# A change to a kernel

A Trainium2 kernel in raw Bass. Each change is traced through the code before it is run; then its result is given, and at the end why.

## The inputs

From the reference program:

~~~python
kernel_name = 'mk_gnn_ffn_d1_gnn_r8_6a5747'
~~~

The reference program's inputs, by name, type and shape:

~~~text
x: float32 [1250, 512]
src: int32 [41250]
dst: int32 [41250]
edge_attr_128: float32 [41250, 128]
L0_gnn_W1: float32 [512, 640]
L0_gnn_b1: float32 [512]
L0_gnn_W2: float32 [512, 512]
L0_gnn_b2: float32 [512]
L0_gnn_W_ih: float32 [1536, 512]
L0_gnn_W_hh: float32 [1536, 512]
L0_gnn_b_ih: float32 [1536]
L0_gnn_b_hh: float32 [1536]
L0_gnn_gamma: float32 [512]
L0_gnn_beta: float32 [512]
L0_gnn_run_mean: float32 [512]
L0_gnn_run_var: float32 [512]
L0_ffn_Wq: float32 [512, 512]
L0_ffn_Wgate: float32 [512, 4]
L0_ffn_Wk: float32 [512, 512]
L0_ffn_Wv: float32 [512, 512]
L0_ffn_Wb: float32 [512, 8]
L0_ffn_Wa: float32 [512, 8]
L0_ffn_A_log: float32 [8]
L0_ffn_dt_bias: float32 [8]
L0_ffn_Wg: float32 [512, 512]
L0_ffn_o_norm_weight: float32 [64]
L0_ffn_Wo: float32 [512, 512]
~~~

## The kernel

This version passes the check below. Parts that the changes do not touch are left out, as marked.

~~~python
from contextlib import ExitStack
import numpy as np
import concourse.bass as bass
from concourse import mybir
F32 = mybir.dt.float32
I32 = mybir.dt.int32
ALU = mybir.AluOpType
ACT = mybir.ActivationFunctionType
AX = mybir.AxisListType
RMAX = bass.bass_isa.ReduceOp.max
N = 1250
D = 512
KC = D // 128
TP = 125
NT = N // TP
E = 41250
ED = 128
ET = E // TP
GT = 5
G = ET // GT
BODY = 2 * GT
RB = 5
AHEAD = 4
NB = ET // BODY
W = 32
NPAD = N + W
C = 32
NC = 40
# ... lines 29 to 31 left out
DK = 64
X = 4
SG = 2 * X
# ... lines 35 to 37 left out
LOG_TERMS = 10
G_FLOOR = -200.0
# ... lines 40 to 46 stand in the diff
    def __init__(self, eng, sem):
        self.eng, self.sem, self.n = eng, sem, 0
    def did(self, ins):
        ins.then_inc(self.sem, 1)
# ... lines 51 to 57 left out
def build(nc, io):
    with ExitStack() as ctx:
# ... lines 60 to 63 left out
        psum = ctx.enter_context(nc.psum_tensor("psum", [128, 8, 512], F32))
        ident = sb("ident", [128, 128])
# ... lines 66 to 68 left out
        accT = sb("accT", [128, KC + 1, NPAD])
# ... lines 70 to 81 left out
            return out
        a = carve([("w2", 128, KC * D), ("w1h", 128, KC * D), ("rlx", 128, (BODY - KC) * D), ("w1e", 128, D), ("b1", TP, D),
# ... lines 84 to 90 stand in the diff
        pg = a["pg"].rearrange("p (s n) -> p s n", s=BODY)
        rl = arena[0:TP, KC * D:(KC + BODY) * D].rearrange("p (s n) -> p s n", s=BODY)
# ... lines 93 to 99 stand in the diff
        whh = bo["whh"].rearrange("p (k n) -> p k n", k=KC)
        aggT = bo["aggT"].rearrange("p (k n) -> p k n", k=KC)
        accf = accT[:, :, :].rearrange("p c n -> p (c n)")
        vec = accf[0:TP, 0:10 * D]
# ... lines 104 to 116 left out
        wreg = arena[:, 4 * NC * 2 * C:4 * NC * 2 * C + 8192]
        gw = wreg[:, 0:NC * 24].rearrange("p (c n) -> p c n", c=NC)
        dec = wreg[:, 6144:6144 + 1600]
        Gam, bDC, wGam = (dec[:, k * 320:(k + 1) * 320].rearrange("p (c n) -> p c n", c=NC) for k in range(3))
        GamC = dec[:, 960:1600].rearrange("p (s c n) -> p s c n", s=2, c=NC)
# ... lines 122 to 133 stand in the diff
        rg = [x.rearrange("p (g i) -> p g i", g=SG) for x in (take(dbuf, 0, 256), take(accf, 5120, 256))]
        wd = [x.rearrange("p (e i) -> p e i", e=X) for x in (take(dbuf, 256, 128), take(accf, 5376, 128))]
        ex = [x.rearrange("p (g i) -> p g i", g=SG) for x in (take(dbuf, 384, 256), take(accf, 5504, 256))]
        kkm = take(dbuf, 640, 128).rearrange("p (h q i) -> p h q i", h=2, q=2)
        at1 = take(dbuf, 768, 256).rearrange("p (g i) -> p g i", g=SG)
        kqc = [take(dbuf, 1024 + 256 * q, 256).rearrange("p (h n) -> p h n", h=4) for q in range(2)]
# ... lines 140 to 157 stand in the diff
        coreT = accf[:, 0:KC * NTOK].rearrange("p (k n) -> p k n", k=KC)
        rt, at_ = {}, 2048
        for name, shape in (("mx", [TT]), ("lg", [TT, X]), ("p", [TT, X]), ("gt", [TT, X, X]), ("eq", [TT, X, X])):
            n = int(np.prod(shape))
# ... lines 162 to 170 left out
        sq = [accf[:, k * D:(k + 1) * D] for k in range(2)]
        gwt = accf[:, 3072:3072 + TT * 96].rearrange("p (t h q g e) -> p t h q g e", t=TT, h=4, q=3, g=2)
        norms = accf[:, 4032:4032 + 2 * TT * H].rearrange("p (q t h) -> p q t h", q=2, t=TT)
        S = {n: sem(n) for n in (
# ... lines 175 to 187 stand in the diff
            eng.wait_ge(S["pass_ok"], 1)
            return eng.value_load(npass[0:1, 0:1], min_val=0, max_val=(N + W - 1) // W)
        @block.sync
        def _(sp):
# ... lines 192 to 194 left out
            sp.dma_start(dsti, io["dst_t"]).then_inc(S["ids_in"], 16)
            sp.dma_start(srci, io["src_t"]).then_inc(S["ids_in"], 16)
            sp.dma_start(w1h, io["w1h_T"].rearrange("(k p) n -> p k n", p=128)).then_inc(S["w1_in"], 16)
            sp.dma_start(a["w1e"], io["w1e_T"]).then_inc(S["w1_in"], 16)
            sp.dma_start(a["b1"], io["b1"].to_broadcast([TP, D])).then_inc(S["w1_in"], 16)
            sp.dma_start(w2, io["w2_T"].rearrange("(k p) n -> p k n", p=128)).then_inc(S["w1_in"], 16)
            for t in range(NT):
                sp.wait_ge(S["P_sb"], t + 1)
                sp.dma_start(P_dram[t * TP:(t + 1) * TP, :], pw[:, t % 2, :]).then_inc(S[f"P_out{t % 2}"], 16)
# ... lines 204 to 210 left out
            sp.dma_start(rows[:, :], io["b2"]).then_inc(S["wih_in"], 16)
            sp.dma_start(wih, io["wih_T"].rearrange("(k p) n -> p k n", p=128)).then_inc(S["wih_in"], 16)
            sp.wait_ge(S["out_d"], 1)
            sp.dma_start(whh, io["whh_T"].rearrange("(k p) n -> p k n", p=128)).then_inc(S["whh_in"], 16)
            sp.wait_ge(S["agg_sb"], 12)
            for k, name in enumerate(("b_ih", "b_hh")):
                sp.dma_start(vec[:, k * 3 * D:(k + 1) * 3 * D], io[name].to_broadcast([TP, 3 * D])).then_inc(S["vec_in"], 16)
            for k, name in enumerate(("gamma", "beta", "run_mean", "run_var")):
                sp.dma_start(vec[:, (6 + k) * D:(7 + k) * D], io[name].to_broadcast([TP, D])).then_inc(S["vec_in"], 16)
            sp.dma_start(wsm, io["wsm"].rearrange("(k p) n -> p k n", p=128)).then_inc(S["wsm_in"], 16)
            sp.dma_start(fixed[:, 0:MASK_COLS], io["cst"]).then_inc(S["cst_in"], 16)
            for name, n in (("alog", H), ("dtb", H), ("onorm", DK)):
                sp.dma_start(f[name], io[name].to_broadcast([128, n])).then_inc(S["cst_in"], 16)
            sp.dma_start(proj["wk"], io["wk"].rearrange("(k p) n -> p k n", p=128)).then_inc(S["wk_in"], 16)
            sp.wait_ge(S["gate_mm"], NT)
            sp.dma_start(proj["wq"], io["wq"].rearrange("(k p) n -> p k n", p=128)).then_inc(S["wq_in"], 16)
            sp.wait_ge(S["x1_ok"], NT)
# ... lines 228 to 234 stand in the diff
                if t >= 2:
# ... lines 236 to 242 stand in the diff
                sp.dma_start(GW_dram[:, t * 128:(t + 1) * 128, :].rearrange("h p n -> p h n"),
                             gwt[:, t].rearrange("p h q g e -> p h (q g e)")).then_inc(S["gw_st"], 16)
            sp.wait_ge(S["gw_st"], 16 * TT)
            sp.wait_ge(S["z_mm"], 2 * TT)
            for h in range(4):
                sp.dma_start(gw[32 * h:32 * h + 32], GW_dram[h].rearrange("(c i) n -> i c n", c=NC)).then_inc(S["gw_in"], 16)
            def systems_out(i, q):
                sp.wait_ge(S["lt_ok"], i * 2 + (q + 1))
# ... lines 251 to 257 stand in the diff
            def four_out(hf, g):
                for i in range(2):
                    for q in range(2):
                        systems_out(g * 2 + (hf * 2 * QG + i), q)
            def four_in(hf, g):
                for q in range(2):
                    sp.wait_ge(S[f"lt_st{q}"], g * 32 + (hf * 32 * QG + 48))
                sp.dma_start(systems[hf][:, bass.ds(g, 1)].rearrange("p q n i -> p (q n i)"),
                             L_dram[bass.ds(g * 128 + hf * QG * 128, 128), :]).then_inc(S[f"l_in{hf}"], 16)
# ... lines 267 to 278 left out
            def inverses_out(hf):
                sp.wait_ge(S["x_ok"], hf + 1)
                sp.dma_start(by_system(X_dram, hf), systems[hf].rearrange("p q n i -> p q (n i)")).then_inc(S["x_st"], 16)
                sp.wait_ge(S["x_st"], 16 * (hf + 1))
            inverses_out(0)
            for q in range(2):
                sp.wait_ge(S[f"kt_st{q}"], 16 * 8 * TT // 2)
# ... lines 286 to 346 stand in the diff
            sp.wait_ge(S["out_st0"], 16 * NT)
        @block.gpsimd
        def _(pool):
            st = Steps(pool, S["pool"])
            nc.gpsimd.iota(a["iota"].bitcast(I32), [[1, W]], base=0, channel_multiplier=0).then_inc(S["iota_ok"], 1)
            st.then(nc.gpsimd.memset(ident[:, :], 0.0))
            nc.gpsimd.memset(a["ones"], 1.0).then_inc(S["consts"], 1)
# ... lines 354 to 359 left out
            n = passes(pool)
            pool.wait_ge(S["P_out0"], 16 * (NT // 2))
# ... lines 362 to 379 stand in the diff
            nc.gpsimd.memset(accf[:, 5760:6272], 0.0).then_inc(S["zeros"], 1)
            pool.wait_ge(S["gw_in"], 16 * 4)
            with pool.Fori(0, NC // 2) as i:
                for q in range(2):
                    pool.wait_ge(S["w_mm"], i * 2 + (q + 1))
                    pool.sem_inc(S["gather_go"], 1)
                    gch = gw[:, bass.ds(i * 2 + q, 1), :].rearrange("p c n -> p (c n)")
                    nc.gpsimd.tensor_tensor(rg[q], gch[:, 0:SG][:, :, None].to_broadcast([128, SG, C]),
                                            f["le"][:, None, :].to_broadcast([128, SG, C]), ALU.mult).then_inc(S["rg_ok"], 1)
                    nc.gpsimd.tensor_tensor(wd[q], gch[:, 16:16 + X][:, :, None].to_broadcast([128, X, C]),
                                            f["eye"][:, None, :].to_broadcast([128, X, C]), ALU.mult).then_inc(S["rg_ok"], 1)
# ... lines 391 to 395 left out
            pool.wait_ge(S["x_st"], 16)
            nc.gpsimd.memset(accf[:, 0:6144], 0.0).then_inc(S["zeros"], 1)
            pool.wait_ge(S["gn_ok"], TT)
            def decay_state(c, hh):
                pool.wait_ge(S[f"s_ok{hh}"], c + 1)
                pool.sem_inc(S["gather_go"], 1)
# ... lines 402 to 427 stand in the diff
            nc.scalar.activation(rstd[:, :], rstd[:, :], ACT.Sqrt).then_inc(S["ln_std"], 1)
            act.sem_inc(S["pg_free"], BODY)
            n = passes(act)
            with act.Fori(0, n + 1) as p:
                def relu(i, k):
                    act.wait_ge(S["pre_add"], p * ET + i * BODY + (RB + k + 1))
                    act.wait_ge(S["relu_free"], p * ET + i * BODY + (k + 1))
                    nc.scalar.activation(rl[:, k, :], pg[:, k, :], ACT.Relu).then_inc(S["pg_free"], 1)
                def sums(i):
                    act.wait_ge(S["relu_free"], p * ET + i * BODY + 2 * BODY)
                    act.wait_ge(S["fold_mm"], p * NB + i + 1)
                    nc.scalar.activation(a["sums"], psum[:, 5, :], ACT.Copy).then_inc(S["sums_ok"], 1)
# ... lines 440 to 520 left out
            with act.Fori(0, NC // 2) as i:
                for q in range(2):
# ... lines 523 to 526 left out
                    nc.scalar.activation(ex[q], psum[:, 2 * q, 0:256].rearrange("p (g i) -> p g i", g=SG), ACT.Exp).then_inc(S["e_ok"], 1)
# ... lines 528 to 535 left out
                    nc.scalar.activation(gate[:, :, t * 128:(t + 1) * 128], psum[:, m_ % 4, :].rearrange("p (k n) -> p k n", k=KC), ACT.Silu)\
                        .then_inc(S["gt_ok"], 1)
# ... lines 538 to 578 stand in the diff
                act.wait_ge(S["cT_mm"], t + 1)
                nc.scalar.activation(coreT[:, :, t * 128:(t + 1) * 128], psum[:, t % 2, :].rearrange("p (k n) -> p k n", k=KC), ACT.Copy)\
                    .then_inc(S["cT_ok"], 1)
            for t in range(TT):
                act.wait_ge(S["cn_a"], t + 1)
                nc.scalar.activation(cstat[:, t, :], cstat[:, t, :], ACT.Sqrt).then_inc(S["cn_b"], 1)
# ... lines 585 to 588 left out
        def _(pe):
# ... lines 590 to 623 left out
                pe.wait_ge(S["pg_free"], tiles + (BODY + ks[-1] + 1))
# ... lines 625 to 631 left out
                nc.tensor.matmul(psum[W:W + 1, 6, 0:BODY * W], a["ones"], oh.rearrange("p g t w -> p (g t w)"),
                                 start=True, stop=True, skip_group_check=True).then_inc(S["deg_mm"], 1)
# ... lines 634 to 685 left out
            for t in range(NT):
# ... lines 687 to 689 left out
                rows_ = slice(t * TP, (t + 1) * TP)
# ... lines 691 to 753 left out
            with pe.Fori(0, NC // 2) as i:
                for q in range(2):
# ... lines 756 to 761 left out
                    for hp in range(4):
                        hh, s_ = hp // 2, hp % 2
# ... lines 764 to 780 left out
            pe.wait_ge(S["zeros"], 3)
            def from_state(c, q, hh):
                if hh == 0:
                    pe.wait_ge(S["kqs"], c + 1)
                pe.wait_ge(S[f"s_ok{hh}"], c + 1)
                pe.sem_inc(S["gather_go"], 1)
                for w_ in range(2):
                    for s_ in range(2):
                        for h2 in range(2):
                            at_ = 64 * s_ + 32 * (h2 ^ w_)
                            m = nc.tensor.matmul(psum[at_:at_ + 32, 4 * hh + w_, 0:256], kqs[q][64 * h2:64 * h2 + 64, 2 * hh + s_, w_, :],
# ... lines 792 to 800 stand in the diff
                pe.sem_inc(S["gather_go"], 1)
                for e in range(X):
# ... lines 803 to 871 stand in the diff
                    pe.wait_ge(S["cT_ok"], t - 1)
                for k in range(KC):
                    m = nc.tensor.transpose(psum[:, t % 2, k * 128:(k + 1) * 128], core[:, t, k * 128:(k + 1) * 128], ident[:, :])
                m.then_inc(S["cT_mm"], 1)
            core_T(0)
            for t in range(NT):
                if t + 1 < TT:
                    core_T(t + 1)
                pe.wait_ge(S["cT_ok"], t + 1)
                if t >= 2:
                    pe.wait_ge(S["out_ok"], t - 1)
# ... lines 883 to 885 left out
                m.then_inc(S["out_mm"], 1)
        @block.vector
        def _(v):
# ... lines 889 to 917 left out
            st.then(nc.vector.tensor_reduce(a["span"], a["high"], AX.X, ALU.max))
            st.then(nc.vector.tensor_copy(npass, a["span"]))
# ... lines 920 to 937 left out
            with v.Fori(0, n + 1) as p:
                PER_PASS = 4
                c0 = base_n + p * PER_PASS
# ... lines 941 to 948 left out
                chain(nc.vector.tensor_copy(a["span"], a["span"]), 4)
# ... lines 950 to 995 left out
            st = Steps(v, S["dve2"])
            v.wait_ge(S["acc_add"], n * G + (G + 2))
            v.sem_inc(S["out_d"], 1)
# ... lines 999 to 1001 left out
            nc.vector.tensor_scalar(rvar, rvar, BN_EPS, None, ALU.add).then_inc(S["bn_pre"], 1)
# ... lines 1003 to 1106 left out
            nc.vector.tensor_tensor(wGam, wGam, gw[:, :, 16:24], ALU.mult).then_inc(S["wgam_ok"], 1)
# ... lines 1108 to 1129 left out
                    nc.vector.tensor_tensor(ex[q], ex[q], bch[:, :, None].to_broadcast([128, SG, C]), ALU.mult).then_inc(S["dve2"], 1)
# ... lines 1131 to 1148 left out
            for hf in range(2):
                XT = systems[hf]
                for q in range(2):
                    v.wait_ge(S[f"at_st{q}"], 16 * NC // 2 + 16)
                v.wait_ge(S[f"l_in{hf}"], 16 * QG)
                st.then(nc.vector.memset(XT.rearrange("p q n i -> p q (n i)")[:, :, ::C + 1], 1.0))
                for j in range(1, C - 1):
# ... lines 1156 to 1159 left out
                    ins = nc.vector.tensor_tensor(XT[:, :, 0:j, j + 1:C], XT[:, :, 0:j, j + 1:C], pr, ALU.add)
                    if j < C - 2:
                        st.then(ins)
                    else:
                        ins.then_inc(S["x_ok"], 1)
            v.wait_ge(S["zeros"], 3)
# ... lines 1166 to 1203 stand in the diff
            def add_output(t):
                v.wait_ge(S["out_mm"], t + 1)
                nc.vector.tensor_tensor(xt[:, t, :], xt[:, t, :], psum[0:TP, 3 + t % 2, :], ALU.add).then_inc(S["out_ok"], 1)
            squares(0)
            for t in range(TT):
                if t + 1 < TT:
                    squares(t + 1)
                v.wait_ge(S["cn_b"], t + 1)
# ... lines 1212 to 1214 left out
                nc.vector.tensor_tensor(core[:, t, :].rearrange("p (k n) -> p k n", k=KC), core[:, t, :].rearrange("p (k n) -> p k n", k=KC),
                                        gate[:, :, t * 128:(t + 1) * 128], ALU.mult).then_inc(S["core_ok"], 1)
# ... lines 1217 to 1220 left out
def _constants():
# ... lines 1222 to 1225 left out
    h2 = p // 64
    parts = [
# ... lines 1228 to 1230 left out
        same,
        blk[:, None] == h2[None, :],
# ... lines 1233 to 1239 stand in the diff
    return np.ascontiguousarray(np.concatenate([x.astype(np.float32) for x in parts], 1))
def kernel(**inputs):
# ... lines 1242 to 1265 left out
    def heads(w, axis, order=order):
        shape = list(w.shape)
        shape[axis:axis + 1] = [H, shape[axis] // H]
        return c(np.take(w.reshape(shape), order, axis=axis).reshape(w.shape))
# ... lines 1270 to 1284 left out
~~~

## The check

Each version is built for the chip and then run in the instruction-level simulator with its race detector on. The run must end, and the outputs must be finite and agree with the reference within bounds. A version can fail by a data race, a semaphore race, a deadlock, NaN or inf, wrong values, a read of memory that it has not written, or a refusal by the build. The simulator fills memory that was never written with NaN and refuses most reads of bytes that still belong to an earlier tile.

## Change 1, to the kernel above

~~~diff
--- before.py
+++ after.py
@@ -40,7 +40,7 @@
 LN_EPS = 1e-5
 BN_EPS = 1e-5
 MASKS = (("gt", 128), ("leb", 128), ("lebx", 128), ("bd", 128), ("s0", 128), ("s1", 128), ("le", C), ("eye", C),
-         ("eye64", 64), ("mask2", 2 * C), ("lt4", X * X))
+         ("mask2", 2 * C), ("lt4", X * X))
 MASK_COLS = sum(n for _, n in MASKS)
 FIXED = MASK_COLS + 2 * H + DK + KC * 20
 class Steps:
@@ -84,7 +84,7 @@
                    ("ea", 128, 2 * GT * TP), ("pg", TP, BODY * D), ("sums", 128, D), ("fold", 128, 2 * W), ("deg", 1, 2 * W), ("oh", TP, 2 * GT * W),
                    ("pw", TP, 2 * D), ("rel", TP, ET), ("dstf", TP, ET), ("dsti", TP, ET), ("srci", TP, ET),
                    ("base", TP, G), ("high", TP, G), ("start", TP, G), ("starti", TP, G), ("iota", TP, W),
-                   ("ones", TP, 1), ("idx", TP, BODY), ("span", TP, 1), ("npass", TP, 1)])
+                   ("ones", TP, 1), ("span", TP, 1), ("npass", TP, 1)])
         w1h = a["w1h"].rearrange("p (k n) -> p k n", k=KC)
         w2 = a["w2"].rearrange("p (k n) -> p k n", k=KC)
         ea = a["ea"].rearrange("p (g n) -> p g n", g=2)
@@ -93,7 +93,7 @@
         oh = a["oh"].rearrange("p (g t w) -> p g t w", g=2, t=GT)
         pw = a["pw"].rearrange("p (s n) -> p s n", s=2)
         rel, dstf = a["rel"], a["dstf"]
-        dsti, srci, starti, idx, npass = (a[x].bitcast(I32) for x in ("dsti", "srci", "starti", "idx", "npass"))
+        dsti, srci, starti, npass = (a[x].bitcast(I32) for x in ("dsti", "srci", "starti", "npass"))
         bo = carve([("w2", 128, KC * D), ("whh", 128, KC * 3 * D), ("aggT", 128, KC * N), ("rz", TP, 2 * D),
                     ("hn", TP, D), ("in", TP, D), ("new", TP, D), ("gap", 128, 2688), ("wih", 128, KC * 3 * D)])
         wih = bo["wih"].rearrange("p (k n) -> p k n", k=KC)
@@ -122,12 +122,11 @@
         htf = ht[:, :, :].rearrange("p t n -> p (t n)")
         systems = [x[:, 0:QG * C * C].rearrange("p (q n i) -> p q n i", q=QG, n=C) for x in (accf, htf)]
         Prod = dbuf[:, 1024:1024 + QG * C * C // 4]
-        KV_dram = nc.dram_tensor("KV_scratch", [NC, 128, 256], F32, kind="Internal").ap()
+        KV_dram = nc.dram_tensor("KV_scratch", [128, NC, 256], F32, kind="Internal").ap()
         GW_dram = nc.dram_tensor("GW_scratch", [4, NTOK, 24], F32, kind="Internal").ap()
         L_dram = nc.dram_tensor("L_scratch", [NC * SG * 4, C * C], F32, kind="Internal").ap()
         X_dram = nc.dram_tensor("X_scratch", [NC * SG * 4, C * C], F32, kind="Internal").ap()
-        A_dram = nc.dram_tensor("A_scratch", [NC, 128, SG * C], F32, kind="Internal").ap()
-        O_dram = nc.dram_tensor("O_scratch", [NC, 128, 128], F32, kind="Internal").ap()
+        A_dram = nc.dram_tensor("A_scratch", [128, NC, SG * C], F32, kind="Internal").ap()
         P_dram = nc.dram_tensor("P_scratch", [N, D], F32, kind="Internal").ap()
         def take(base, at, n):
             return base[:, at:at + n]
@@ -140,18 +139,16 @@
         kbc = [take(accf, 5760 + 256 * q, 256).rearrange("p (h n) -> p h n", h=4) for q in range(2)]
         lt = [take(dbuf, 1536 + 256 * q, 256).rearrange("p (g i) -> p g i", g=SG) for q in range(2)]
         at = [take(dbuf, 2048 + 256 * q, 256).rearrange("p (g i) -> p g i", g=SG) for q in range(2)]
-        xbd, abd, dgd = ([take(accf, 1024 * k + 512 * q, 512).rearrange("p (g i) -> p g i", g=SG) for q in range(2)] for k in range(3))
-        qss = [take(accf, 3072 + 512 * q, 512) for q in range(2)]
+        xbd, abd = ([take(accf, 2048 * k + 1024 * q, 1024).rearrange("p (c g i) -> p c g i", c=2, g=SG) for q in range(2)] for k in range(2))
         state = take(accf, 4096, 1024)
-        sdec = take(accf, 5120, 1024)
+        qss = [take(accf, 5120 + 512 * q, 512) for q in range(2)]
+        kvg = [take(wreg, 512 * q, 512).rearrange("p (c n) -> p c n", c=2) for q in range(2)]
+        kqs = [take(wreg, 1024 + 256 * q, 256).rearrange("p (h q n) -> p h q n", h=4, q=2) for q in range(2)]
+        resid, ksd, ups = (take(wreg, 1536 + 512 * k, 512) for k in range(3))
+        usb = [take(wreg, 3072 + 512 * q, 512) for q in range(2)]
+        osb = [take(wreg, 4096 + 128 * q, 128) for q in range(2)]
+        sdec = take(wreg, 4352, 1024)
         state4, sdec4 = (x.rearrange("p (s h e v) -> p s h e v", s=2, h=2, e=X) for x in (state, sdec))
-        kvc = [take(wreg, 960 + 256 * q, 256) for q in range(2)]
-        kch = [kvc[q][:, 0:128].rearrange("p (h n) -> p h n", h=2) for q in range(2)]
-        vch = [kvc[q][:, 128:256] for q in range(2)]
-        kqs = [take(wreg, 1472 + 256 * q, 256).rearrange("p (h q n) -> p h q n", h=4, q=2) for q in range(2)]
-        resid, ksd, ups = (take(wreg, 2752 + 512 * k, 512) for k in range(3))
-        usb = [take(wreg, 4288 + 512 * q, 512) for q in range(2)]
-        osb = [take(wreg, 5312 + 128 * q, 128) for q in range(2)]
         core = htf.rearrange("p (t n) -> p t n", t=TT)
         sqb = wreg[:, 0:512]
         cstat = wreg[:, 512:592].rearrange("p (t h) -> p t h", t=TT)
@@ -175,13 +172,13 @@
             *(f"tok_in{k}" for k in range(2)), "w1_in", "ids_in", "consts", "dve", "pool", "ln_mv", "ln_std", "ln_h", "ln_T", "ln_hT",
             "P_mm", "P_sb", "P_out0", "P_out1", "spans", "base_ok", "pass_ok",
             "ea_in0", "ea_in1", "pre_mm", "pre_add", "relu_free", "oh_ok", "sums_ok", "fold_mm", "deg_mm", "deg_ok", "acc_add",
-            "pg_free", "idx_ok", "out_d", "iota_ok", "gather_go", "wih_in", "whh_in", "vec_in",
+            "pg_free", "out_d", "iota_ok", "gather_go", "wih_in", "whh_in", "vec_in",
             "agg_mm", "agg_sb", "gate_mm", "gate_rd", "rz_pre", "rz", "n_pre", "n_ok", "x1_ok", "ln2_mv", "ln2_std", "ln2_h", "ln2_T",
             "ln2_hT", "wsm_in", "wk_in", "wq_in", "wvg_in", "cst_in", "z_mm", "z_ok", "ss_ok", "nrm_ok", "kq_ok", "kqT_mm", "kqT_ok", "kt_st0", "kt_st1",
             "sm_mm", "lg_pre", "p_ok", "ab_pre", "ab_ok", "gw_ok", "gw_st", "gw_in", "vg_mm", "v_ok", "v_st0", "v_st1", "gt_ok", "gn_ok",
             "dec_mm", "dec_ok", "rg_ok", "dkq_ok", "kk_mm", "w_mm", "kk_rd", "at1_ok", "d_mm", "e_ok", "lt_ok", "at_ok", "lt_st0", "lt_st1", "at_st0", "at_st1",
-            "l_in0", "l_in1", "x_ok", "x_st", "x_in0", "x_in1", "kv_in0", "kv_in1", "a_in0", "a_in1", "kqs", "dg_ok", "wgam_ok", *(f"{x}{hh}" for x in ("ks_mm", "qs_ok", "r_ok", "u_mm", "u_ok", "up_ok", "su_mm", "sd_ok", "s_ok", "o_mm") for hh in range(2)),
-            "o_ok", "o_st0", "o_st1", "core_in", "core_last", "cn_a", "cn_b", "core_ok", "cT_mm", "cT_ok", "out_mm", "out_ok", "out_st0", "zeros", "dve2", "bn_std", "bn_pre")}
+            "l_in0", "l_in1", "x_ok", "x_st", "x_in0", "x_in1", "kv_in0", "kv_in1", "a_in0", "a_in1", "kqs", "wgam_ok", *(f"{x}{hh}" for x in ("ks_mm", "qs_ok", "r_ok", "u_mm", "u_ok", "up_ok", "su_mm", "sd_ok", "s_ok", "o_mm") for hh in range(2)),
+            "o_ok0", "o_ok1", "o_st0", "o_st1", "cn_a", "cn_b", "core_ok", "cT_mm", "cT_ok", "out_mm", "out_ok", "out_st0", "zeros", "dve2", "bn_std", "bn_pre")}
         gath = [sem(f"gathered{k}") for k in range(BODY)]
         block = ctx.enter_context(nc.Block())
         def passes(eng):
@@ -228,7 +225,7 @@
             for name in ("wv", "wg", "wo"):
                 sp.dma_start(proj[name], io[name].rearrange("(k p) n -> p k n", p=128)).then_inc(S["wvg_in"], 16)
             def by_chunk(dram, t, q, tile, n, done):
-                sp.dma_start(dram[4 * t + q].rearrange("(h i) n -> i h n", h=4),
+                sp.dma_start(dram[:, 4 * t + q, :].rearrange("(h i) n -> i h n", h=4),
                              tile[32 * q:32 * q + 32, :].rearrange("p (h n) -> p h n", h=4)).then_inc(done, 16)
             for t in range(TT):
                 sp.wait_ge(S["kq_ok"], t + 1)
@@ -236,7 +233,7 @@
                     sp.wait_ge(S[f"kt_st{t % 2}"], 16 * 8 * (t // 2))
                 for q in range(4):
                     for g in range(2):
-                        sp.dma_start(KV_dram[4 * t + q, :, 64 * g:64 * g + 64].rearrange("(h i) k -> i h k", h=4),
+                        sp.dma_start(KV_dram[:, 4 * t + q, 64 * g:64 * g + 64].rearrange("(h i) k -> i h k", h=4),
                                      kq[32 * q:32 * q + 32, 0, t, 256 * g:256 * g + 256].rearrange("p (h k) -> p h k", h=4)).then_inc(S[f"kt_st{t % 2}"], 16)
             sp.wait_ge(S["gw_ok"], 12)
             for t in range(TT):
@@ -251,7 +248,7 @@
                 sp.dma_start(L_dram[bass.ds((i * 2 + q) * (SG * 4), SG * 4), :].rearrange("(g h) (j i) -> (h j) g i", h=4, j=C),
                              lt[q]).then_inc(S[f"lt_st{q}"], 16)
                 sp.wait_ge(S["at_ok"], i * 2 + (q + 3))
-                sp.dma_start(A_dram[bass.ds(i * 2 + q, 1), :, :].rearrange("c p n -> p (c n)"),
+                sp.dma_start(A_dram[:, bass.ds(i * 2 + q, 1), :].rearrange("p c n -> p (c n)"),
                              at[q].rearrange("p g i -> p (g i)")).then_inc(S[f"at_st{q}"], 16)
             def by_system(dram, hf):
                 return dram[hf * QG * 128:(hf + 1) * QG * 128, :].rearrange("(q p) n -> p q n", p=128)
@@ -286,61 +283,45 @@
                 sp.wait_ge(S[f"v_st{q}"], 16 * 4 * TT // 2)
                 sp.wait_ge(S[f"at_st{q}"], 16 * NC // 2 + 16)
             sp.wait_ge(S["zeros"], 3)
-            def load_inverses(c, q):
+            def load_inverses(g, q):
                 for h in range(4):
-                    sp.dma_start(xbd[q][32 * h:32 * h + 32, :, 32 * (h % 2):32 * (h % 2) + 32],
-                                 X_dram[bass.ds(c * (SG * 4), SG * 4), :].rearrange("(g h) (j i) -> h j g i", h=4, j=C)[h])\
+                    sp.dma_start(xbd[q][32 * h:32 * h + 32, :, :, 32 * (h % 2):32 * (h % 2) + 32].rearrange("p c g i -> p (c g) i"),
+                                 X_dram[bass.ds(g * (2 * SG * 4), 2 * SG * 4), :].rearrange("(g h) (j i) -> h j g i", h=4, j=C)[h])\
                         .then_inc(S[f"x_in{q}"], 16)
-            def load_keys_values(c, q):
-                sp.dma_start(kvc[q], KV_dram[bass.ds(c, 1), :, :].rearrange("c p n -> p (c n)")).then_inc(S[f"kv_in{q}"], 16)
-            def load_attention(c, q):
+            def load_keys_values(g, q):
+                sp.dma_start(kvg[q].rearrange("p c n -> p (c n)"),
+                             KV_dram[:, bass.ds(g * 2, 2), :].rearrange("p c n -> p (c n)")).then_inc(S[f"kv_in{q}"], 16)
+            def load_attention(g, q):
                 for h in range(4):
-                    sp.dma_start(abd[q][32 * h:32 * h + 32, :, 32 - 32 * (h % 2):64 - 32 * (h % 2)],
-                                 A_dram[bass.ds(c, 1), 32 * h:32 * h + 32, :].rearrange("c p (g i) -> p (c g) i", g=SG))\
+                    sp.dma_start(abd[q][32 * h:32 * h + 32, :, :, 32 - 32 * (h % 2):64 - 32 * (h % 2)].rearrange("p c g i -> p (c g) i"),
+                                 A_dram[32 * h:32 * h + 32, bass.ds(g * 2, 2), :].rearrange("p c (g i) -> p (c g) i", g=SG))\
                         .then_inc(S[f"a_in{q}"], 16)
             for q in range(2):
                 load_keys_values(q, q)
                 load_inverses(q, q)
                 load_attention(q, q)
             inverses_out(1)
-            def next_loads(c, q):
-                sp.wait_ge(S["u_mm1"], c + 1)
-                load_inverses(c + 2, q)
-                sp.wait_ge(S["su_mm1"], c + 1)
-                load_keys_values(c + 2, q)
-            def next_attention(c, q):
-                sp.wait_ge(S["o_mm1"], c + 1)
-                load_attention(c + 2, q)
-            def store_output(c, q):
-                sp.wait_ge(S["o_ok"], c * 2 + 2)
-                sp.dma_start(O_dram[bass.ds(c, 1), :, :].rearrange("c p n -> (c p) n"), osb[q]).then_inc(S[f"o_st{q}"], 16)
             last_tile = NC // 4 - 1
-            def output_back(j, r, done):
-                sp.wait_ge(S[f"o_st{r % 2}"], done)
-                sp.dma_start(core[32 * r:32 * r + 32, bass.ds(j, 1), :].rearrange("p t (h n) -> p (t h) n", h=4),
-                             O_dram[bass.ds(j * 4 + r, 1), :, :].rearrange("c (h i) n -> i (c h) n", h=4)).then_inc(S["core_last" if j is last_tile else "core_in"], 16)
-            def stores(j, r):
-                return j * 32 + 16 * (r // 2) + 16
-            next_loads(0, 0)
+            def store_output(j, r, c):
+                sp.wait_ge(S["o_ok0"], c + 1)
+                sp.wait_ge(S["o_ok1"], c + 1)
+                for h in range(4):
+                    sp.dma_start(core[32 * r:32 * r + 32, bass.ds(j, 1), 128 * h:128 * h + 128].rearrange("p t n -> p (t n)"),
+                                 osb[r % 2][32 * h:32 * h + 32, :]).then_inc(S[f"o_st{r % 2}"], 16)
+            def four_chunks(j, more):
+                for r in range(4):
+                    c, q, g = j * 4 + r, r // 2, j * 2 + r // 2
+                    if more and r % 2 == 1:
+                        sp.wait_ge(S["u_mm1"], c + 1)
+                        load_inverses(g + 2, q)
+                        sp.wait_ge(S["su_mm1"], c + 1)
+                        load_keys_values(g + 2, q)
+                        sp.wait_ge(S["o_mm1"], c + 1)
+                        load_attention(g + 2, q)
+                    store_output(j, r, c)
             with sp.Fori(0, last_tile) as j:
-                for r in range(4):
-                    c = j * 4 + r
-                    next_loads(c + 1, (r + 1) % 2)
-                    next_attention(c, r % 2)
-                    store_output(c, r % 2)
-                    if r:
-                        output_back(j, r - 1, stores(j, r - 1))
-                output_back(j, 3, stores(j, 3))
-            for r in range(4):
-                c = last_tile * 4 + r
-                if r == 0:
-                    next_loads(c + 1, 1)
-                if r < 2:
-                    next_attention(c, r)
-                store_output(c, r % 2)
-                if r:
-                    output_back(last_tile, r - 1, stores(last_tile, r - 1))
-            output_back(last_tile, 3, stores(last_tile, 3))
+                four_chunks(j, True)
+            four_chunks(last_tile, False)
             for t in range(NT):
                 sp.wait_ge(S["out_ok"], t + 1)
                 sp.dma_start(io["out"][t * TP:(t + 1) * TP, :], xt[:, t, :]).then_inc(S["out_st0"], 16)
@@ -362,18 +343,12 @@
             pool.wait_ge(S["P_out1"], 16 * (NT // 2))
             pool.wait_ge(S["ids_in"], 32)
             with pool.Fori(0, n + 1) as p:
-                with pool.Fori(0, NB) as i:
-                    for h in range(2):
-                        pool.wait_ge(S["pg_free"], p * ET + i * BODY + (h + 1) * GT)
-                        pool.sem_inc(S["gather_go"], 1)
-                        nc.gpsimd.tensor_copy(idx[:, h * GT:h * GT + GT],
-                                              srci[:, bass.ds(i * BODY + h * GT, GT)]).then_inc(S["idx_ok"], 1)
-                        pool.wait_ge(S["idx_ok"], p * (2 * NB) + i * 2 + (h + 1))
-                        pool.sem_inc(S["gather_go"], 1)
-                        for k in range(h * GT, h * GT + GT):
-                            nc.gpsimd.indirect_dma_start(
-                                pg[:, k, :], None, P_dram, bass.IndirectOffsetOnAxis(ap=idx[:, k:k + 1], axis=0)
-                            ).then_inc(gath[k], 16)
+                for k in range(ET):
+                    pool.wait_ge(S["pg_free"], p * ET + (k + 1))
+                    pool.sem_inc(S["gather_go"], 1)
+                    nc.gpsimd.indirect_dma_start(
+                        pg[:, k % BODY, :], None, P_dram, bass.IndirectOffsetOnAxis(ap=srci[:, k:k + 1], axis=0)
+                    ).then_inc(gath[k % BODY], 16)
             pool.wait_ge(S["out_d"], 1)
             nc.gpsimd.memset(hT[:, :, N:NTOK], 0.0).then_inc(S["zeros"], 1)
             pool.wait_ge(S["x1_ok"], NT)
@@ -402,26 +377,12 @@
                 nc.gpsimd.tensor_tensor(sdec4[:, :, hh], state4[:, :, hh],
                                         GamC[:, :, bass.ds(c, 1), hh * X:(hh + 1) * X].rearrange("p s c n -> p s (c n)")[:, :, :, None]
                                         .to_broadcast([128, 2, X, DK]), ALU.mult).then_inc(S[f"sd_ok{hh}"], 1)
-            def query_decay(c, q):
-                nc.gpsimd.tensor_tensor(dgd[q], f["eye64"][:, None, :].to_broadcast([128, SG, 64]),
-                                        wGam[:, bass.ds(c, 1), :].rearrange("p c n -> p (c n)")[:, :, None].to_broadcast([128, SG, 64]),
-                                        ALU.mult).then_inc(S["dg_ok"], 1)
-            pool.wait_ge(S["zeros"], 3)
-            pool.wait_ge(S["wgam_ok"], 1)
-            for q in range(2):
-                query_decay(q, q)
             for hh in range(2):
                 decay_state(0, hh)
-            with pool.Fori(0, NC // 2 - 1) as i:
-                for q in range(2):
-                    c = i * 2 + (q + 1)
-                    for hh in range(2):
-                        decay_state(c, hh)
-                    pool.wait_ge(S["o_mm1"], c)
-                    pool.sem_inc(S["gather_go"], 1)
-                    query_decay(c + 1, q)
-            for hh in range(2):
-                decay_state(NC - 1, hh)
+            with pool.Fori(1, NC - 1) as c:
+                for hh in range(2):
+                    decay_state(c, hh)
+            decay_state(NC - 1, 0)
         @block.scalar
         def _(act):
             act.wait_ge(S["ln_mv"], 1)
@@ -538,41 +499,51 @@
             act.wait_ge(S["zeros"], 3)
             def stage_keys(c, q):
                 nc.scalar.activation(kqs[q], kqT[:, :, bass.ds(c, 1)].rearrange("p q c h i -> p (c h) q i"), ACT.Copy).then_inc(S["kqs"], 1)
+            def stage_next(c, q):
+                act.wait_ge(S["ks_mm1"], c * 2)
+                act.sem_inc(S["gather_go"], 1)
+                stage_keys(c + 1, 1 - q)
             def queries_back(c, q, hh):
                 act.wait_ge(S[f"ks_mm{hh}"], c * 2 + 2)
-                nc.scalar.activation(qss[q][:, hh * 256:(hh + 1) * 256], psum[:, 4 * hh + 1, 0:256], ACT.Copy).then_inc(S[f"qs_ok{hh}"], 1)
+                act.sem_inc(S["gather_go"], 1)
+                for e in range(X):
+                    g_ = hh * X + e
+                    ins = nc.scalar.activation(qss[q][:, g_ * 64:(g_ + 1) * 64], psum[:, 4 * hh + 1, e * 64:(e + 1) * 64], ACT.Copy,
+                                               scale=wGam[:, bass.ds(c, 1), g_:g_ + 1].rearrange("p c n -> p (c n)"))
+                ins.then_inc(S[f"qs_ok{hh}"], 1)
             def update_back(c, q, hh):
                 act.wait_ge(S[f"up_ok{hh}"], c + 1)
                 nc.scalar.activation(usb[q][:, hh * 256:(hh + 1) * 256], psum[:, 4 * hh + 2, 0:256], ACT.Copy).then_inc(S[f"u_ok{hh}"], 1)
             def output_ready(c, q, hh):
                 act.wait_ge(S[f"o_mm{hh}"], c + 1)
-                nc.scalar.activation(osb[q][:, hh * 64:(hh + 1) * 64], psum[:, 4 * hh + 3, 0:64], ACT.Copy).then_inc(S["o_ok"], 1)
-            def chunk(c, q, i, first, last):
+                nc.scalar.activation(osb[q][:, hh * 64:(hh + 1) * 64], psum[:, 4 * hh + 3, 0:64], ACT.Copy).then_inc(S[f"o_ok{hh}"], 1)
+            def chunk(c, q, n, stored, more=True):
+                if n >= 1:
+                    update_back(c - 1, 1 - q, 1)
+                if n >= 2:
+                    output_ready(c - 2, q, 1)
                 queries_back(c, q, 0)
-                queries_back(c, q, 1)
-                if not last:
-                    act.sem_inc(S["gather_go"], 1)
-                    stage_keys(c + 2, q)
-                if not first:
-                    if i is not None:
-                        act.wait_ge(S[f"o_st{1 - q}"], i * 16 + (16 * q - 16))
+                if n >= 1:
+                    if more:
+                        stage_next(c, q)
+                    if stored is not None:
+                        act.wait_ge(S[f"o_st{1 - q}"], stored)
                     output_ready(c - 1, 1 - q, 0)
                 update_back(c, q, 0)
-                update_back(c, q, 1)
-                if not first:
-                    output_ready(c - 1, 1 - q, 1)
+                queries_back(c, q, 1)
+            act.wait_ge(S["wgam_ok"], 1)
             for q in range(2):
                 stage_keys(q, q)
-            chunk(0, 0, None, True, False)
-            chunk(1, 1, None, False, False)
-            chunk(2, 0, None, False, False)
-            chunk(3, 1, 1, False, False)
+            for c in range(4):
+                chunk(c, c % 2, c, None if c < 3 else 64)
             with act.Fori(2, NC // 2 - 1) as i:
                 for q in range(2):
-                    chunk(i * 2 + q, q, i, False, False)
-            for c in range(NC - 2, NC):
-                chunk(c, c % 2, NC // 2 - 1, False, True)
-            act.wait_ge(S["o_st1"], 16 * (NC // 2 - 1))
+                    chunk(i * 2 + q, q, 4, i * 64 + (64 * q - 64))
+            for q in range(2):
+                chunk(NC - 2 + q, q, 4, 32 * NC + (64 * q - 128), q == 0)
+            update_back(NC - 1, 1, 1)
+            output_ready(NC - 2, 0, 1)
+            act.wait_ge(S["o_st1"], 64 * (NC // 2 - 1))
             for hh in range(2):
                 output_ready(NC - 1, 1, hh)
             def core_back(t):
@@ -792,9 +763,9 @@
                                                  state[64 * h2:64 * h2 + 64, (2 * s_ + hh) * 256:(2 * s_ + hh) * 256 + 256],
                                                  start=True, stop=True, skip_group_check=True, tile_position=(64 * h2, at_))
                     m.then_inc(S[f"ks_mm{hh}"], 1)
-            def solve(c, q, i, hh, first):
+            def solve(c, r, i, hh, first):
                 if hh == 0:
-                    pe.wait_ge(S[f"x_in{q}"], i * 64 + 64)
+                    pe.wait_ge(S[f"x_in{r // 2}"], i * 64 + 64)
                 pe.wait_ge(S[f"r_ok{hh}"], c + 1)
                 if not first:
                     pe.wait_ge(S[f"u_ok{hh}"], c)
@@ -803,69 +774,71 @@
                     g_ = hh * X + e
                     for s_ in range(2):
                         rows_ = slice(64 * s_, 64 * s_ + 64)
-                        m = nc.tensor.matmul(psum[rows_, 4 * hh + 2, e * 64:(e + 1) * 64], xbd[q][rows_, g_, :], resid[rows_, g_ * 64:(g_ + 1) * 64],
+                        m = nc.tensor.matmul(psum[rows_, 4 * hh + 2, e * 64:(e + 1) * 64], xbd[r // 2][rows_, r % 2, g_, :], resid[rows_, g_ * 64:(g_ + 1) * 64],
                                              start=True, stop=True, skip_group_check=True)
                 m.then_inc(S[f"u_mm{hh}"], 1)
-            def add_to_state(c, q, i, hh):
+            def add_to_state(c, r, i, hh):
                 if hh == 0:
-                    pe.wait_ge(S[f"kv_in{q}"], i * 16 + 16)
+                    pe.wait_ge(S[f"kv_in{r // 2}"], i * 16 + 16)
                 pe.wait_ge(S[f"qs_ok{hh}"], c + 1)
                 pe.wait_ge(S[f"up_ok{hh}"], c + 1)
                 pe.sem_inc(S["gather_go"], 1)
                 for s_ in range(2):
                     for h2 in range(2):
                         rows_ = slice(64 * s_ + 32 * h2, 64 * s_ + 32 * h2 + 32)
-                        m = nc.tensor.matmul(psum[64 * h2:64 * h2 + 64, 4 * hh + s_, 256:512], kch[q][rows_, hh, :],
+                        m = nc.tensor.matmul(psum[64 * h2:64 * h2 + 64, 4 * hh + s_, 256:512], kvg[r // 2][rows_, r % 2, hh * 64:hh * 64 + 64],
                                              ups[rows_, hh * 256:hh * 256 + 256], start=True, stop=True, skip_group_check=True,
                                              tile_position=(64 * s_ + 32 * h2, 64 * h2))
                 m.then_inc(S[f"su_mm{hh}"], 1)
-            def from_queries(c, q, hh):
-                if hh == 0:
-                    pe.wait_ge(S["dg_ok"], c + 1)
-                if not (isinstance(c, int) and c == 0):
-                    pe.wait_ge(S["o_ok"], c * 2 + (hh - 1))
+            def from_queries(c, r, hh, first):
+                if not first:
+                    pe.wait_ge(S[f"o_ok{hh}"], c)
+                pe.wait_ge(S[f"qs_ok{hh}"], c + 1)
                 pe.sem_inc(S["gather_go"], 1)
                 for e in range(X):
                     g_ = hh * X + e
                     for s_ in range(2):
                         rows_ = slice(64 * s_, 64 * s_ + 64)
-                        nc.tensor.matmul(psum[rows_, 4 * hh + 3, 0:64], dgd[q][rows_, g_, :], qss[q][rows_, g_ * 64:(g_ + 1) * 64],
+                        nc.tensor.matmul(psum[rows_, 4 * hh + 3, 0:64], ident[rows_, 64 * s_:64 * s_ + 64], qss[r % 2][rows_, g_ * 64:(g_ + 1) * 64],
                                          start=(e == 0), stop=False, skip_group_check=True)
-            def attend(c, q, i, hh):
+            def attend(c, r, i, hh):
                 if hh == 0:
-                    pe.wait_ge(S[f"a_in{q}"], i * 64 + 64)
+                    pe.wait_ge(S[f"a_in{r // 2}"], i * 64 + 64)
                 pe.wait_ge(S[f"u_ok{hh}"], c + 1)
                 pe.sem_inc(S["gather_go"], 1)
                 for e in range(X):
                     g_ = hh * X + e
                     for s_ in range(2):
                         rows_ = slice(64 * s_, 64 * s_ + 64)
-                        m = nc.tensor.matmul(psum[rows_, 4 * hh + 3, 0:64], abd[q][rows_, g_, :], usb[q][rows_, g_ * 64:(g_ + 1) * 64],
+                        m = nc.tensor.matmul(psum[rows_, 4 * hh + 3, 0:64], abd[r // 2][rows_, r % 2, g_, :], usb[r % 2][rows_, g_ * 64:(g_ + 1) * 64],
                                              start=False, stop=(e == X - 1), skip_group_check=True)
                 m.then_inc(S[f"o_mm{hh}"], 1)
-            def chunk(c, q, i, first):
-                j = i if q else i - 1
-                from_state(c, q, 0)
-                from_state(c, q, 1)
-                if not first:
-                    from_queries(c - 1, 1 - q, 0)
-                    attend(c - 1, 1 - q, j, 0)
-                solve(c, q, i, 0, first)
-                if not first:
-                    from_queries(c - 1, 1 - q, 1)
-                solve(c, q, i, 1, first)
-                add_to_state(c, q, i, 0)
-                if not first:
-                    attend(c - 1, 1 - q, j, 1)
-                add_to_state(c, q, i, 1)
-            chunk(0, 0, 0, True)
-            chunk(1, 1, 0, False)
-            with pe.Fori(1, NC // 2) as i:
-                for q in range(2):
-                    chunk(i * 2 + q, q, i, False)
+            def chunk(i, r, first):
+                c = i * 4 + r
+                b, rb, ib, b0 = c - 1, (r - 1) % 4, i - (r == 0), first and r == 1
+                before = not (first and r == 0)
+                from_state(c, r % 2, 0)
+                if before:
+                    add_to_state(b, rb, ib, 1)
+                    from_queries(b, rb, 0, b0)
+                solve(c, r, i, 0, not before)
+                if before:
+                    attend(b, rb, ib, 0)
+                from_state(c, r % 2, 1)
+                add_to_state(c, r, i, 0)
+                if before:
+                    from_queries(b, rb, 1, b0)
+                solve(c, r, i, 1, not before)
+                if before:
+                    attend(b, rb, ib, 1)
+            for r in range(4):
+                chunk(0, r, True)
+            with pe.Fori(1, NC // 4) as i:
+                for r in range(4):
+                    chunk(i, r, False)
             for hh in range(2):
-                from_queries(NC - 1, 1, hh)
-                attend(NC - 1, 1, NC // 2 - 1, hh)
+                from_queries(NC - 1, 3, hh, False)
+                attend(NC - 1, 3, NC // 4 - 1, hh)
             def core_T(t):
                 pe.wait_ge(S["core_ok"], t + 1)
                 if t >= 2:
@@ -1166,38 +1139,50 @@
             for hh in range(2):
                 v.sem_inc(S[f"s_ok{hh}"], 1)
             base4 = st.n
-            with v.Fori(0, NC // 2) as i:
-                for q in range(2):
-                    c = i * 2 + q
-                    c0 = base4 + i * 4 + 2 * q
-                    def half(x, hh):
-                        return x[:, hh * 256:(hh + 1) * 256].rearrange("p (e v) -> p e v", e=X)
-                    def bank(k, hh):
-                        return psum[:, 4 * hh + k, 0:256].rearrange("p (e v) -> p e v", e=X)
-                    def per_system(x, hh):
-                        return x[:, bass.ds(c, 1), hh * X:(hh + 1) * X].rearrange("p c n -> p (c n)")[:, :, None].to_broadcast([128, X, DK])
-                    for hh in range(2):
-                        v.wait_ge(S[f"ks_mm{hh}"], c * 2 + 1)
-                        nc.vector.tensor_tensor(half(ksd, hh), bank(0, hh), per_system(Gam, hh), ALU.mult).then_inc(S["dve2"], 1)
-                        v.wait_ge(S[f"kv_in{q}"], i * 16 + 16)
-                        v.wait_ge(S["dve2"], c0 + hh + 1)
-                        nc.vector.tensor_tensor(half(resid, hh), vch[q][:, hh * DK:(hh + 1) * DK][:, None, :].to_broadcast([128, X, DK]),
-                                                half(ksd, hh), ALU.subtract).then_inc(S[f"r_ok{hh}"], 1)
-                    for hh in range(2):
-                        v.wait_ge(S[f"u_mm{hh}"], c + 1)
-                        nc.vector.tensor_tensor(half(ups, hh), bank(2, hh), per_system(bDC, hh), ALU.mult).then_inc(S[f"up_ok{hh}"], 1)
-                    for hh in range(2):
-                        v.wait_ge(S[f"su_mm{hh}"], c + 1)
-                        v.wait_ge(S[f"sd_ok{hh}"], c + 1)
-                        nc.vector.tensor_tensor(state4[:, :, hh].rearrange("p s e v -> p s (e v)"), sdec4[:, :, hh].rearrange("p s e v -> p s (e v)"),
-                                                psum[:, 4 * hh:4 * hh + 2, 256:512], ALU.add).then_inc(S[f"s_ok{hh}"], 1)
+            def half(x, hh):
+                return x[:, hh * 256:(hh + 1) * 256].rearrange("p (e v) -> p e v", e=X)
+            def bank(k, hh):
+                return psum[:, 4 * hh + k, 0:256].rearrange("p (e v) -> p e v", e=X)
+            def per_system(x, c, hh):
+                return x[:, bass.ds(c, 1), hh * X:(hh + 1) * X].rearrange("p c n -> p (c n)")[:, :, None].to_broadcast([128, X, DK])
+            def residual(c, r, i, hh):
+                v.wait_ge(S[f"ks_mm{hh}"], c * 2 + 1)
+                nc.vector.tensor_tensor(half(ksd, hh), bank(0, hh), per_system(Gam, c, hh), ALU.mult).then_inc(S["dve2"], 1)
+                v.wait_ge(S[f"kv_in{r // 2}"], i * 16 + 16)
+                v.wait_ge(S["dve2"], c * 2 + (base4 + hh + 1))
+                nc.vector.tensor_tensor(half(resid, hh), kvg[r // 2][:, r % 2, 128 + hh * DK:128 + (hh + 1) * DK][:, None, :].to_broadcast([128, X, DK]),
+                                        half(ksd, hh), ALU.subtract).then_inc(S[f"r_ok{hh}"], 1)
+            def update(c, hh):
+                v.wait_ge(S[f"u_mm{hh}"], c + 1)
+                nc.vector.tensor_tensor(half(ups, hh), bank(2, hh), per_system(bDC, c, hh), ALU.mult).then_inc(S[f"up_ok{hh}"], 1)
+            def new_state(c, hh):
+                v.wait_ge(S[f"su_mm{hh}"], c + 1)
+                v.wait_ge(S[f"sd_ok{hh}"], c + 1)
+                nc.vector.tensor_tensor(state4[:, :, hh].rearrange("p s e v -> p s (e v)"), sdec4[:, :, hh].rearrange("p s e v -> p s (e v)"),
+                                        psum[:, 4 * hh:4 * hh + 2, 256:512], ALU.add).then_inc(S[f"s_ok{hh}"], 1)
+            def chunk(i, r, first):
+                c = i * 4 + r
+                residual(c, r, i, 0)
+                if not first:
+                    new_state(c - 1, 1)
+                update(c, 0)
+                residual(c, r, i, 1)
+                new_state(c, 0)
+                update(c, 1)
+            for r in range(4):
+                chunk(0, r, r == 0)
+            with v.Fori(1, NC // 4) as i:
+                for r in range(4):
+                    chunk(i, r, False)
             st.n = base4 + 2 * NC
             v.wait_ge(S["gn_ok"], TT)
             def squares(t):
                 if t == 0:
-                    v.wait_ge(S["core_in"], 16 * (NC - 4))
+                    v.wait_ge(S["o_st0"], 64 * (NC // 2 - 2))
+                    v.wait_ge(S["o_st1"], 64 * (NC // 2 - 2))
                 elif t == TT - 1:
-                    v.wait_ge(S["core_last"], 16 * 4)
+                    v.wait_ge(S["o_st0"], 64 * (NC // 2))
+                    v.wait_ge(S["o_st1"], 64 * (NC // 2))
                 st.then(nc.vector.tensor_tensor(sqb, core[:, t, :], core[:, t, :], ALU.mult))
                 st.then(nc.vector.tensor_reduce(cstat[:, t, :], sqb.rearrange("p (h v) -> p h v", h=H), AX.X, ALU.add))
                 nc.vector.tensor_scalar(cstat[:, t, :], cstat[:, t, :], 1.0 / DK, 1e-5, ALU.mult, ALU.add).then_inc(S["cn_a"], 1)
@@ -1233,7 +1218,6 @@
         blk[:, None] == 2 + h2[None, :],
         j[:, None] <= i[None, :],
         j[:, None] == i[None, :],
-        (p % 64)[:, None] == np.arange(64)[None, :],
         np.concatenate([-1.0 * (i[None, :] > j[:, None]), i[None, :] >= j[:, None]], 1),
         np.broadcast_to((i[None, :X] < i[:X, None]).reshape(1, X * X), (128, X * X)),
     ]
~~~

### Trace

1. Hunks in order.
- MASKS and `_constants` lose `eye64`. `carve` loses `idx`.
- `KV_dram` and `A_dram` become partition-major, and `O_dram` goes.
- `xbd`/`abd` hold two chunks per slot (accf 0..4096). `state` stays at 4096. `qss` moves to 5120..6144.
- In `wreg`: `kvg` 0..1024, `kqs` 1024..1536, `resid/ksd/ups` 1536..3072, `usb` 3072..4096, `osb` 4096..4352, `sdec` 4352..5376.
- `o_ok` splits in two; `dg_ok`, `idx_ok`, `core_in` and `core_last` go.
- SP loads pairs of chunks and stores `osb` straight into `core`.
- Pool gathers with `srci` columns and loses `query_decay`.
- ACT scales queries by `wGam`. PE, ACT and DVE get a new chunk order. `squares` waits on `o_st0/1`.

2. Constants. `eye64` stood between `eye` and `mask2` in both lists and leaves both, so the columns still line up. Its only printed reader, `query_decay`, is gone.

3. Gather. ET = 330, BODY = 10. Tile k waits `pg_free >= p*ET + k + 1`. ACT starts the count at 10, so k=0 passes at 1 and k=10 needs 11, which is the relu of tile 0. In pass 1, k=0 needs 331, the relu of tile 320, which used slot 0. Each `gath[k % BODY]` has one DMA in flight, because that relu follows its gather. `srci` is complete at `ids_in` 32. The `idx` copy and its wait leave together.

4. DRAM layouts. `dram[:, 4*t+q, :]` is [128, n] and splits as (h i). The pair load `KV_dram[:, ds(2g,2), :]` gives 512 contiguous floats per partition. X rows are chunk*32 + g*4 + h, so ds(g*64, 64) with h=4 gives 16 systems, matching xbd's (c g), whose strides 512 and 64 merge. A's (c g) merges with strides 256 and 32. All partition steps are in dim 0.

5. Does `kvg` (wreg 0..1024) overwrite `gw` (0..960) while it is read? The printed `gw` readers are Pool's `rg`/`wd`, and DVE's `wGam` product at line 1107. Both precede `x_ok`; SP loads after `zeros >= 3`, behind Pool's `x_st` wait, which follows `x_ok`. SP also waits for every `at_st`. Other readers of `gw`, if any, lie in omitted lines. The printed readers are ordered.

6. Zeroed padding. The Pool memset covers accf 0..6144, hence all of xbd, abd, state and qss. SP fills only the diagonal or off-diagonal blocks, so the other halves stay zero.

7. SP loads. The first loads are groups 0 and 1. At r=1 of tile j, SP waits `u_mm1`, `su_mm1`, `o_mm1` >= 4j+2, then loads group 2j+2 into slot 0. At r=3 it loads 2j+3 into slot 1. j=8 loads groups 18 and 19; the last tile loads none. xbd, kvg and abd each have their final PE reader behind the named count, and matmuls complete in order. DVE's kvg read precedes `r_ok1`, then `u_mm1`.
Counts: `x_in`, `a_in` reach 64*10 = 640 and PE's i=9 asks 640; `kv_in` reaches 160 and is asked 160.

8. Can SP's r=1 wait for `o_mm1 >= 4j+2` starve PE? `attend(4j+1,1)` is in PE chunk 4j+2, which needs slot 1, group 2j+1, already issued. The r=3 wait needs PE chunk 4j+4, which uses slot 0, loaded at r=1. No cycle.

9. Stores. ACT writes `osb[0]` for chunk 2i only after `o_st0 >= 64*i`: c=3 waits 64, c=5 (i=2) waits 128, c=37 waits 1152, c=39 waits 1216. Odd chunks wait 64(i-1): c=38 waits 1152, and the tail waits `o_st1` 1216. So two chunks' increments never mix. SP waits for both `o_ok0` and `o_ok1` >= c+1. `squares(0)` asks 64*18 = 1152; chunk 36's store is behind ACT's own wait at 1152, so no later increment can stand in. The last asks 1280 = 64*20. `core` overlays systems[1], read out by `inverses_out(1)`, which waits `x_st` 32 first.

10. PE banks.
- `from_state(c,0)` writes banks 0 and 1 after `s_ok0 >= c+1`, when DVE has read the update columns.
- `add_to_state(c-1,1)` writes banks 4 and 5 after `qs_ok1` and `up_ok1` >= c, so ACT's read of bank 5 and DVE's of bank 4 are done.
- `from_state(c,1)` waits `s_ok1 >= c+1`, behind `new_state(c-1,1)`.
- `solve` writes banks 2 and 6 after `u_ok >= c`, and ACT's read follows DVE's through `up_ok`.
- `from_queries` writes banks 3 and 7 after `o_ok{hh} >= c` of its own chunk. Chunk 0 skips that with nothing earlier to read.
The `start=(e==0)` matmul clears bank 3 or 7 in its own quadrants only, and no other group lives in those banks, so accumulation into `attend` holds.

11. Liveness across engines, chunk c. ACT begins with `update_back(c-1,1)` and `output_ready(c-2,1)`, both fed by PE chunk c-1 and DVE `update(c-1,1)`. PE's `from_state(c,1)` needs `new_state(c-1,1)`, which DVE issues right after `residual(c,0)`. PE's `from_queries(c-1,1)` needs `o_ok1 >= c-1`, given at ACT chunk c's start. ACT's `output_ready(c-1,0)` needs `attend(c-1,0)`, which stands before `from_state(c,1)`. No cycle.
At the end, `from_queries(39,1)` needs `o_ok1` 39, given by `output_ready(38,0,1)`, before ACT's `o_st1` wait.

12. Keys. Chunks 0 and 1 are staged first; chunk c stages c+1 after `ks_mm1 >= 2c`, meaning chunk c-1 has finished with that slot. Chunk 38 stages 39 and chunk 39 none, 40 in all. qss, usb, ups and resid halves are rewritten only after a PE count later than their last reader.

13. DVE and Pool. `dve2` is asked base4+2c+hh+1, exactly two increments per chunk. Pool runs decay 0, 1..38, and (39,0); DVE calls `new_state(39,0)` but never (39,1). Pool no longer waits `wgam_ok` or `zeros`. Is its state memset complete? `s_ok` comes from DVE after its `zeros >= 3`. GamC's writer is in omitted lines; DVE's solve, reached through `x_st`, comes later than the decay preparation.

14. Arithmetic and legality. The old diagonal matrix wGam[p] applied to qss equals identity times a row-scaled query; `ident[rows_, 64s:64s+64]` is that identity at matching partitions. ScalarE takes a [128,1] pointer scale, so `wGam[:, ds(c,1), g_:g_+1]` fits; whether a register-held offset is accepted there the Trainium skill does not say. `act.wait_ge(S["wgam_ok"], 1)` orders the read.

15. Ending reuse. `sqb` (0..512) and `cstat` (512..592) overlay kvg. DVE has passed `su_mm1 >= 39` and `su_mm0 >= 40`, so PE's kvg reads are over. `coreT` overlays xbd, abd and state after `cT_mm`, behind all solves.

16. Weighing. No printed fault remains. The riskiest new access is kvg over `gw`, closed by SP's `zeros >= 3`; next is the dynamic scale operand. The forecast is a pass.

Verdict before the run: it passes the check (chance of passing: 80 in 100).

### Result

The version passed the check. It also gave the right result on a Trainium2 chip.

## Why change 1 passed

A near version failed with a data race:

~~~text
RaceCondition: Single-core race (core 0)
WRITE(accT) without proper synchronization with prior op READ(accT) which is Pool instruction #536, but this WRITE is only synchronized with Pool instructions through #535.
Prior Instruction I-3341 :  PL TensorTensor out=[dt.float32@arena_set+14848:[[24584, 128], [512, 2], [1, 256]]] in=[dt.float32@accT_set+4352:[[6410, 128], [512, 2], [1, 256]], dt.float32@arena_set:R[Pool_tmp_3346][[24584, 128], [320, 2], [1, 4], [0, 64]]] op=AluOpType.mult  update:S[sd_ok1]++1
[cut]
~~~

From that version to this one:

~~~diff
--- before.py
+++ after.py
@@ -380,7 +380,8 @@
             for hh in range(2):
                 decay_state(0, hh)
-            with pool.Fori(0, NC - 1) as c:
+            with pool.Fori(1, NC - 1) as c:
                 for hh in range(2):
-                    decay_state(c + 1, hh)
+                    decay_state(c, hh)
+            decay_state(NC - 1, 0)
         @block.scalar
         def _(act):
~~~

The easiest place to break is the end of the state recurrence. DVE's new `chunk` defers half 1: `new_state(c - 1, 1)` runs inside chunk c, so the last such call is for chunk 38 and `new_state(39, 1)` never runs. No printed line then waits for a fortieth `sd_ok1`.

The near version still ran `decay_state(c + 1, hh)` for both halves up to chunk 39. The message names that read: Pool #536, `accT_set+4352`, which is `state` at 4096 plus 256 for hh=1, with `update:S[sd_ok1]++1`. The writer is cut off. It is likely ACT's `coreT` copy, since `coreT` covers `accf` columns 0 to 5119 and so all of `state`. That writer was ordered with Pool only through #535, likely `decay_state(39, 0)`.

Here Pool ends with `decay_state(NC - 1, 0)`. DVE's `v.wait_ge(S[f"sd_ok{hh}"], c + 1)` in `new_state(39, 0)` waits for it. DVE then reaches `core_ok`, PE reaches `cT_mm`, and ACT writes `coreT` after that. The kernel before the change ran both halves for chunk 39, but its DVE loop waited for both `sd_ok` counts.

The rule comes from the message: a write must be synchronized with every earlier compute instruction of another engine that reads its bytes, even when the result of that reader is unused.

The trace in hindsight. The forecast was right. Step 13 holds the deciding fact, that Pool runs only (39,0) and DVE never calls (39,1), but it does not say that a decay of (39,1) would have no waiter. Step 15 orders the `coreT` overlay "behind all solves" and leaves out Pool's read of `state`, which is closed by the `sd_ok0` wait at 40. Step 16 put the main risk at `kvg` over `gw`, elsewhere than the near version's fault. 

The result settles step 14's doubt: the `wGam` scale at a register-held offset builds, and gives the right result on the chip. Steps 5 and 13 rested partly on left-out readers of `gw` and the left-out writer of `GamC`; the simulator found no race there.

To carry over. When a reordered recurrence drops its last update, drop the producer step that only that update waited for, or check that every later write over the bytes it reads, and every later read or write of the bytes it writes, is still ordered after it.
